# A change to a kernel

A Trainium2 kernel in Tile for eight cores. Each change is traced through the code before it is run; then its result is given, and at the end why.

## The inputs

From the reference program:

~~~python
kernel_name = 'mk_conv_attn_hybrid_d2_conv_nchw256_8f0463'
~~~

The reference program's inputs, by name, type and shape, before any split over the cores:

~~~text
x: bfloat16 [8, 256, 32, 32]
L0_conv_q_w: bfloat16 [256, 256]
L0_conv_kv_w: bfloat16 [512, 256]
L0_conv_proj_w: bfloat16 [256, 256]
L0_conv_proj_b: bfloat16 [256]
L0_conv_norm_w: bfloat16 [256]
L0_conv_norm_b: bfloat16 [256]
L0_conv_global_tokens: bfloat16 [256]
L0_conv_ln1_w: bfloat16 [1]
L0_conv_ln1_b: bfloat16 [1]
L0_conv_gqk_w: bfloat16 [512, 256]
L0_conv_gqk_b: bfloat16 [512]
L0_conv_dconv_w: bfloat16 [4, 256, 1, 3, 3]
L0_conv_dconv_b: bfloat16 [4, 256]
L1_attn_Wq: bfloat16 [256, 256]
L1_attn_bq: bfloat16 [256]
L1_attn_Wk: bfloat16 [256, 256]
L1_attn_bk: bfloat16 [256]
L1_attn_Wv: bfloat16 [256, 256]
L1_attn_bv: bfloat16 [256]
L1_ffn_Wr: bfloat16 [256, 8]
L1_ffn_br: bfloat16 [8]
L1_ffn_W1: bfloat16 [8, 256, 256]
L1_ffn_b1: bfloat16 [8, 256]
L1_ffn_g1: bfloat16 [8, 256]
L1_ffn_be1: bfloat16 [8, 256]
L1_ffn_m1: bfloat16 [8, 256]
L1_ffn_v1: bfloat16 [8, 256]
L1_ffn_W2: bfloat16 [8, 256, 256]
L1_ffn_b2: bfloat16 [8, 256]
L1_ffn_g2: bfloat16 [8, 256]
L1_ffn_be2: bfloat16 [8, 256]
L1_ffn_m2: bfloat16 [8, 256]
L1_ffn_v2: bfloat16 [8, 256]
L1_ffn_Wo: bfloat16 [8, 256, 256]
L1_ffn_bo: bfloat16 [8, 256]
~~~

## The kernel

This version passes the check below. Parts that the changes do not touch are left out, as marked.

~~~python
from contextlib import ExitStack
import concourse.tile as tile
import concourse.bass as bass
from concourse import mybir
F = mybir.dt.float32
B = mybir.dt.bfloat16
ACT = mybir.ActivationFunctionType
ALU = mybir.AluOpType
AX = mybir.AxisListType
ET = mybir.EngineType
NK = 1426
NKP = 1440
LOFF = [0, 1024, 1280, 1401]
LDIM = [32, 16, 11, 5]
POFF = [0, 1156, 1480, 1649]
PTOT = 1698
def input_shard_spec():
    return {"x": (("core_a", "core_b", "hbm"), None, None, None)}
def kernel(tc, ins, outs):
    nc = tc.nc
    V, S, G, T = nc.vector, nc.scalar, nc.gpsimd, nc.tensor
    SC0 = 32 ** -0.5
    SC1 = 256 ** -0.5
    LIM = 36.0
    PRI = 600
    with tc.sbuf_pool(name="sb", bufs=1) as sb, tc.sbuf_pool(name="wk", bufs=3) as wk, ExitStack() as ctx, ExitStack() as ctx_ps, tc.tile_pool(name="dr", bufs=1, space=bass.MemoryType.DRAM) as dr:
        at_ctx = tc.sbuf_pool(name="at", bufs=1)
        at = at_ctx.__enter__()
        tmp_ctx = tc.sbuf_pool(name="tmp", bufs=1)
        tmp = tmp_ctx.__enter__()
        def mk(shape, dt, name):
            return sb.tile(shape, dt, name=name)
        def ma(shape, dt, name):
            return at.tile(shape, dt, name=name)
        def mt(shape, dt, name):
            return tmp.tile(shape, dt, name=name)
        def load(eng, shape, src, name, mk=mk):
            t = mk(shape, B, name)
            eng.dma_start(out=t[:], in_=src)
            return t
        def loadt(eng, shape, src, name):
            return load(eng, shape, src, name, mt)
        x = ma([128, 2, 1024], B, "x")
        xin = ins["x"][0].rearrange("(a p) h w -> a p (h w)", p=128)
        ln1b = load(nc.gpsimd, [128, 1], ins["L0_conv_ln1_b"].rearrange("(a c) -> a c", a=1).to_broadcast([128, 1]), "ln1b")
        nc.sync.dma_start(out=x[:, 0, :], in_=xin[0])
        nc.scalar.dma_start(out=x[:, 1, :], in_=xin[1])
        kvw = loadt(nc.sync, [128, 4, 256], ins["L0_conv_kv_w"].rearrange("(a p) c -> p a c", p=128), "kvw")
        qw = loadt(nc.scalar, [128, 2, 256], ins["L0_conv_q_w"].rearrange("(a p) c -> p a c", p=128), "qw")
        dwv = mk([128, 2, 36], B, "dwv")
        for a in range(2):
            (nc.sync, nc.scalar)[a].dma_start(out=dwv[:, a, :].rearrange("p (l t) -> p l t", l=4),
                                in_=ins["L0_conv_dconv_w"].rearrange("l (a p) o kh kw -> a p l (o kh kw)", p=128)[a])
        dcr = load(nc.sync, [4, 256], ins["L0_conv_dconv_b"][:, :], "dcr")
        nw = load(nc.sync, [128, 2], ins["L0_conv_norm_w"].rearrange("(a p) -> p a", p=128), "nw")
        projw = loadt(nc.sync, [128, 2, 256], ins["L0_conv_proj_w"].rearrange("(a p) c -> p a c", p=128), "projw")
        wq = load(nc.sync, [128, 2, 256], ins["L1_attn_Wq"].rearrange("(a p) c -> p a c", p=128), "wq")
        wkk = load(nc.sync, [128, 2, 256], ins["L1_attn_Wk"].rearrange("(a p) c -> p a c", p=128), "wkk")
        wv = load(nc.sync, [128, 2, 256], ins["L1_attn_Wv"].rearrange("(a p) c -> p a c", p=128), "wv")
        nb = load(nc.sync, [128, 2], ins["L0_conv_norm_b"].rearrange("(a p) -> p a", p=128), "nb")
        projb = load(nc.sync, [1, 256], ins["L0_conv_proj_b"].rearrange("(a c) -> a c", a=1), "projb")
        bq = load(nc.sync, [128, 2], ins["L1_attn_bq"].rearrange("(a p) -> p a", p=128), "bq")
        bv = load(nc.sync, [1, 256], ins["L1_attn_bv"].rearrange("(a c) -> a c", a=1), "bv")
        br = load(nc.sync, [1, 8], ins["L1_ffn_br"].rearrange("(a c) -> a c", a=1), "br")
        gqkw = mt([128, 2, 2, 256], B, "gqkw")
        gqkb = mk([128, 2, 2], B, "gqkb")
        for a in range(2):
            for hh in range(4):
                r0 = (a * 4 + hh) * 64
                nc.sync.dma_start(out=gqkw[32 * hh:32 * hh + 32, a, :, :],
                                  in_=ins["L0_conv_gqk_w"][r0:r0 + 64, :].rearrange("(t j) c -> j t c", t=2))
                nc.sync.dma_start(out=gqkb[32 * hh:32 * hh + 32, a, :],
                                  in_=ins["L0_conv_gqk_b"][r0:r0 + 64].rearrange("(t j) -> j t", t=2))
        prm = mt([8, 10, 256], B, "prm")
        for i, k in enumerate(["b1", "g1", "be1", "m1", "v1", "b2", "g2", "be2", "m2", "v2"]):
            nc.sync.dma_start(out=prm[:, i, :], in_=ins["L1_ffn_" + k][:, :])
        wr = load(nc.sync, [128, 2, 8], ins["L1_ffn_Wr"].rearrange("(a p) e -> p a e", p=128), "wr")
        bo = load(nc.sync, [8, 256], ins["L1_ffn_bo"][:, :], "bo")
        w1 = load(nc.sync, [128, 8, 2, 256], ins["L1_ffn_W1"].rearrange("e (a p) h -> p e a h", p=128), "w1")
        w2 = load(nc.sync, [128, 8, 2, 256], ins["L1_ffn_W2"].rearrange("e (a p) h -> p e a h", p=128), "w2")
        wo = load(nc.sync, [128, 8, 2, 256], ins["L1_ffn_Wo"].rearrange("e (a p) h -> p e a h", p=128), "wo")
        eps5 = mk([128, 1], F, "eps5")
        V.memset(eps5[:], 1e-5)
        eps3 = mk([128, 1], F, "eps3")
        V.memset(eps3[:], 1e-3)
        gm = mk([128, 16, 8], F, "gm")
        G.memset(gm[:], 0.125)
        G.affine_select(out=gm[:], in_=gm[:], compare_op=ALU.is_ge, fill=0.0, base=0,
                        pattern=[[-8, 16], [0, 8]], channel_multiplier=1)
        G.affine_select(out=gm[:], in_=gm[:], compare_op=ALU.is_ge, fill=0.0, base=7,
                        pattern=[[8, 16], [0, 8]], channel_multiplier=-1)
        ident = mk([128, 128], B, "ident")
        identf = mk([128, 128], F, "identf")
        for t in (ident, identf):
            V.memset(t[:], 0.0)
            G.affine_select(out=t[:], in_=t[:], compare_op=ALU.not_equal, fill=1.0, base=0,
                            pattern=[[-1, 128]], channel_multiplier=1)
        i32 = mk([128, 32], B, "i32")
        for g in range(4):
            V.tensor_copy(i32[32 * g:32 * g + 32, :], ident[32 * g:32 * g + 32, 32 * g:32 * g + 32])
        kp = mt([128, 4, PTOT], B, "kp")
        for l in range(4):
            d = LDIM[l]
            w = d + 2
            v = kp[:, :, POFF[l]:POFF[l] + w * w]
            rows = v.rearrange("p m (y x) -> p m y x", x=w)
            G.memset(rows[:, :, 0:w:w - 1, :], 0.0)
            G.memset(v[:, :, w - 1:w - 1 + w * (d + 1)].rearrange("p m (y x) -> p m y x", x=w)[:, :, :, 0:2], 0.0)
        pk = mk([128, 4, 256], B, "pk")
        V.memset(pk[:], -1.0 / 256)
        for c in range(4):
            G.affine_select(out=pk[32 * c:32 * c + 32], in_=pk[32 * c:32 * c + 32], compare_op=ALU.not_equal,
                            fill=1.0 - 1.0 / 256, base=-(c % 2) * 128, pattern=[[-32, 4], [1, 256]],
                            channel_multiplier=-1)
        ones32 = mk([128, 32], B, "ones32")
# ... lines 116 to 118 left out
        X = mt([128, 4, NKP], B, "X")
# ... lines 120 to 135 left out
        gl = mk([128, 1], F, "gl")
        with tc.manual_schedule(engines={ET.Activation}):
            S.activation(gl[:], ln1b[:], ACT.Gelu)
            tbl = S.preload_act_table_set("natural_log_exp_and_others")
        def after_tbl(i):
            tc.add_manual_dep(i.ins, tbl.ins.name, mybir.DependencyInfo(
                mybir.DependencyClass.NoSync, mybir.DependencyReason.DATA), reason="act table")
            return i
        def rsqrt(out, in_, eps, tmp):
            after_tbl(S.activation(tmp, in_, ACT.Ln, bias=eps))
            S.activation(out, tmp, ACT.Exp, scale=-0.5)
        xn = mt([128, 2, 1024], B, "xn")
        qT = ma([128, 2, 1024], B, "qT")
        khat = ma([128, 2, NKP], B, "khat")
        vhat = ma([128, 11, 256], B, "vhat")
        att = ma([128, 2, 1024], B, "att")
        msb = mk([128, 2, 256], B, "msb")
        xb = ma([128, 8, 256], F, "xb")
        wvT = mk([128, 2, 256], B, "wvT")
        amat = mk([128, 2, 256], B, "amat")
        qb = mk([128, 2], F, "qb")
        bvb = mk([128, 256], F, "bvb")
        brb = mk([128, 8], F, "brb")
        c1 = mk([128, 2, 2, 8], F, "c1")
        with tc.psum_pool(name="pa", bufs=6, reuse_waits="tile") as pa, \
                tc.psum_pool(name="pm", bufs=2, reuse_waits="tile") as pm_:
            def ps(dt=F):
                return pa.tile([128, 512], dt, name="mm")
            def pq(dt=F):
                return pm_.tile([128, 512], dt, name="mi")
            ei = [0]
            def evac(out, in_):
                ei[0] += 1
                if ei[0] % 5 in (0, 2):
                    V.tensor_copy(out, in_)
                else:
                    S.copy(out, in_)
            st = mk([128, 2, 2, 6], F, "st")
            mv = mk([128, 2, 2], F, "mv")
            for a in range(2):
                for i in range(2):
                    V.bn_stats(st[:, a, i, :], x[:, a, 512 * i:512 * i + 512])
                V.bn_aggr(mv[:, a, :], st[:, a].rearrange("p i s -> p (i s)"))
            ex = mk([128, 2, 2], F, "ex")
            V.tensor_copy(ex[:, 0, :], mv[:, :, 0])
            V.tensor_tensor(ex[:, 1, :], mv[:, :, 0], mv[:, :, 0], ALU.mult)
            V.tensor_tensor(ex[:, 1, :], ex[:, 1, :], mv[:, :, 1], ALU.add)
            gp = ps()
            T.matmul(gp[:, 0:4], gm[:].rearrange("p a b -> p (a b)"), ex[:].rearrange("p a b -> p (a b)"),
                     start=True, stop=True)
            gs = mk([128, 4], F, "gs")
            V.tensor_copy(gs[:], gp[:, 0:4])
            gv = mk([128, 2], F, "gv")
            V.tensor_tensor(gv[:], gs[:, 0:2], gs[:, 0:2], ALU.mult)
            V.tensor_tensor(gv[:], gs[:, 2:4], gv[:], ALU.subtract)
            grs = mk([128, 2], F, "grs")
            rsqrt(grs[:], gv[:], eps5[:], gv[:])
            gnm = mk([128, 2], F, "gnm")
            V.scalar_tensor_tensor(gnm[:], gs[:, 0:2], -1.0, grs[:], ALU.mult, ALU.mult)
            for a in range(2):
                xn_last = V.tensor_scalar(xn[:, a, :], x[:, a, :], grs[:, a:a + 1], gnm[:, a:a + 1], ALU.mult, ALU.add)
            behind_xn = ExitStack()
            behind_xn.enter_context(tc.issue_after(xn_last.ins))
            pjT = mt([128, 2, 256], B, "pjT")
            pjp = mt([128, 2, 8, 32], B, "pjp")
            xt = mt([128, 8, 256], B, "xt")
            def misc_xt():
                for t in range(4):
                    p = pq(B)
                    for k in range(4):
                        T.transpose(p[:, 128 * k:128 * k + 128], x[:, k % 2, 256 * t + 128 * (k // 2):256 * t + 128 * (k // 2) + 128], ident[:])
                    S.copy(xt[:, 2 * t:2 * t + 2, :].rearrange("p t c -> p (t c)"), p[:])
            misc_xt()
            kvwT = mt([128, 2, 512], B, "kvwT")
            qwT = mt([128, 2, 256], B, "qwT")
            for kc in range(2):
                p = ps(B)
                for m in range(4):
                    T.transpose(p[:, 128 * m:128 * m + 128], kvw[:, m, 128 * kc:128 * kc + 128], ident[:])
                S.copy(kvwT[:, kc, :], p[:])
            for kc in range(2):
                p = ps(B)
                for m in range(2):
                    T.transpose(p[:, 128 * m:128 * m + 128], qw[:, m, 128 * kc:128 * kc + 128], ident[:])
                S.copy(qwT[:, kc, :].rearrange("p (h d) -> p d h", h=8),
                       p[:, 0:256].rearrange("p (d h) -> p d h", h=8))
            dv4 = dwv[:].rearrange("p a (l t) -> p a l t", l=4)
            V.tensor_scalar(dv4[:, :, :, 4:5], dv4[:, :, :, 4:5], 1.0, None, ALU.add)
            dg = mt([128, 72, 32], B, "dg")
            for l in range(4):
                for a in range(2):
                    o = a * 36 + l * 9
                    V.tensor_tensor(dg[:, o:o + 9, :], i32[:].unsqueeze(1).to_broadcast([128, 9, 32]),
                                    dwv[:, a, 9 * l:9 * l + 9].unsqueeze(2).to_broadcast([128, 9, 32]), ALU.mult)
            p = pq()
            for c in range(4):
                for g in range(4):
                    o = (c % 2) * 128 + g * 32
                    T.matmul(p[32 * c:32 * c + 32, 4 * g:4 * g + 4], dcr[0:4, o:o + 32], ident[0:4, 0:4],
                             start=True, stop=True, tile_position=(0, 32 * c), skip_group_check=True)
            dcbf = mk([128, 4, 4], F, "dcbf")
            V.tensor_copy(dcbf[:].rearrange("p g l -> p (g l)"), p[:, 0:16])
            nws = mk([128, 2], F, "nws")
            V.tensor_scalar(nws[:], nw[:], SC0, None, ALU.mult)
            behind_xn.close()
            xp = mt([128, 2, 402], B, "xp")
            xv = x[:].rearrange("p a (y x) -> p (a y) x", x=32)
            def add(o, a, b):
                G.tensor_tensor(o, a, b, ALU.add)
            def pool11(o, i, sl):
                mid, ends = sl(o, 1, 10, 1), sl(o, 0, 11, 10)
                add(mid, sl(i, 2, 27, 3), sl(i, 3, 28, 3))
                add(mid, mid, sl(i, 4, 29, 3))
                add(mid, mid, sl(i, 5, 30, 3))
                add(ends, sl(i, 0, 30, 29), sl(i, 1, 31, 29))
                add(ends, ends, sl(i, 2, 32, 29))
                G.tensor_scalar(ends, ends, 4.0 / 3, 0.0, ALU.mult, ALU.add)
            def pool5(o, i, h, sl):
                lo, mid, hi = sl(o, 0, 2, 1), sl(o, 2, 3, 1), sl(o, 3, 5, 1)
                add(lo, sl(h, 0, 4, 3), sl(h, 1, 5, 3))
                add(lo, lo, sl(h, 2, 6, 3))
                add(lo, lo, sl(i, 6, 13, 6))
                add(hi, sl(h, 10, 14, 3), sl(h, 11, 15, 3))
                add(hi, hi, sl(h, 12, 16, 3))
                add(hi, hi, sl(i, 19, 26, 6))
                add(mid, sl(h, 6, 7, 1), sl(h, 7, 8, 1))
                add(mid, mid, sl(h, 8, 9, 1))
                add(mid, mid, sl(h, 9, 10, 1))
                G.tensor_scalar(mid, mid, 7.0 / 8, 0.0, ALU.mult, ALU.add)
            def slx(t, a, b, s):
                return t[:, :, a:b:s]
            def sly(t, a, b, s):
                return t[:, :, a:b:s, :]
            h2s = mt([128, 64, 16], F, "h2s")
            o2 = mt([128, 2, 16, 16], F, "o2")
            h11 = mt([128, 64, 11], F, "h11")
            o11 = mt([128, 2, 11, 11], F, "o11")
            h5 = mt([128, 64, 5], F, "h5")
            h5p = mt([128, 2, 16, 5], F, "h5p")
            o5 = mt([128, 2, 5, 5], F, "o5")
            add(h2s[:], xv[:, :, 0:32:2], xv[:, :, 1:32:2])
            h2v = h2s[:].rearrange("p (a y) x -> p a y x", a=2)
# ... lines 278 to 284 left out
            grl = mk([128, 3, 2], F, "grl")
            for i, n in enumerate((4, 16, 49)):
                V.tensor_scalar(grl[:, i, :], grs[:], 1.0 / n, None, ALU.mult)
            for i, (t, off, d) in enumerate(((o2, 0, 16), (o11, 256, 11), (o5, 377, 5))):
                for a in range(2):
                    G.tensor_scalar(xp[:, a, off:off + d * d], t[:, a].rearrange("p i j -> p (i j)"),
                                    grl[:, i, a:a + 1], gnm[:, a:a + 1], ALU.mult, ALU.add)
            def padded(l, m):
                d = LDIM[l]
                return kp[:, m, POFF[l]:POFF[l] + (d + 2) * (d + 2)].rearrange("p (y x) -> p y x", x=d + 2)
            for n in range(2):
                for m in range(4):
                    p = ps()
                    for kc in range(2):
                        T.matmul(p[:], kvwT[:, kc, 128 * m:128 * m + 128], xn[:, kc, 512 * n:512 * n + 512],
                                 start=kc == 0, stop=kc == 1)
                    evac(padded(0, m)[:, 1 + 16 * n:17 + 16 * n, 1:33], p[:].rearrange("p (y x) -> p y x", x=32))
            for m in range(2):
                for n in range(2):
# ... lines 304 to 307 left out
                    if n:
                        V.tensor_scalar(qT[:, m, 512 * n:512 * n + 512], p[:], nws[:, m:m + 1], None, ALU.mult)
                    else:
                        S.activation(qT[:, m, 512 * n:512 * n + 512], p[:], ACT.Copy, scale=nws[:, m:m + 1])
            fg = [True]
            PS = [ps]
            def conv_taps(l, y0, ny, pg, t0, t1):
                d = LDIM[l]
                for tap in range(t0, t1):
                    dy, dx = tap // 3, tap % 3
                    for c in range(4):
                        for g in pg:
                            T.matmul(pg[g][32 * c:32 * c + 32, 0:ny * d],
                                     dg[32 * g:32 * g + 32, (c % 2) * 36 + l * 9 + tap, :],
                                     padded(l, c)[32 * g:32 * g + 32, y0 + dy:y0 + dy + ny, dx:dx + d],
                                     start=tap == 0, stop=tap == 8, tile_position=(32 * g, 32 * c))
                if t1 < 9:
                    return
                for g in pg:
                    o = LOFF[l] + y0 * d
                    if not fg[0] or g % 2:
                        V.tensor_scalar(X[:, g, o:o + ny * d], pg[g][:, 0:ny * d], dcbf[:, g, l:l + 1], None, ALU.add)
                    else:
                        S.activation(X[:, g, o:o + ny * d], pg[g][:, 0:ny * d], ACT.Identity, bias=dcbf[:, g, l:l + 1])
            def conv_items(l, y0, ny, gs_, step):
                pg = {}
                def piece(t0):
                    if t0 == 0:
                        for g in gs_:
                            pg[g] = PS[0]()
                    conv_taps(l, y0, ny, pg, t0, t0 + step)
                return [lambda t0=t0: piece(t0) for t0 in range(0, 9, step)]
            def conv(l, y0, ny):
                for f in conv_items(l, y0, ny, range(4), 9):
                    f()
            kc_ = mt([128, 2, NKP], B, "kc_")
            sq = mt([128, 2, NKP], B, "sq")
            rk = mt([128, NKP], B, "rk")
            lnk = mt([128, 512], F, "lnk")
            vst = mk([128, 12, 6], F, "vst")
            vmv = mk([128, 12, 2], F, "vmv")
            vraw = mt([128, 12, 256], B, "vraw")
            xl = mt([128, 4, 4, 32], B, "xl")
            vrs = mk([128, 12], F, "vrs")
            vln = mk([128, 12], F, "vln")
            def kv_k(n0, n1, ms=(0, 1)):
                w = n1 - n0
                for m in ms:
                    p = PS[0]()
                    for g in range(4):
                        T.matmul(p[:, 0:w], pk[0:64, g, 128 * m:128 * m + 128], X[0:64, g, n0:n1],
                                 start=g == 0, stop=g == 3)
                    if fg[0] and m:
                        S.copy(kc_[:, m, n0:n1], p[:, 0:w])
                    else:
                        V.tensor_copy(kc_[:, m, n0:n1], p[:, 0:w])
                    eng = V if fg[0] else G
                    eng.tensor_tensor(sq[:, m, n0:n1], kc_[:, m, n0:n1], kc_[:, m, n0:n1], ALU.mult)
            def kv_v(j):
                p = PS[0]()
                for g in range(4):
                    if j < 11:
                        lhs = X[64:128, g, 128 * j:128 * j + 128]
                    else:
                        lhs = xl[64:128, g].rearrange("p r k -> p (r k)")
                    T.matmul(p[:, 0:256], lhs, pk[64:128, g, :], start=g == 0, stop=g == 3)
                if fg[0]:
                    S.copy(vraw[:, j, :], p[:, 0:256])
                else:
                    V.tensor_copy(vraw[:, j, :], p[:, 0:256])
                V.bn_stats(vst[:, j, :], vraw[:, j, :])
                V.bn_aggr(vmv[:, j, :], vst[:, j, :])
            def kv_r(n0, n1):
                w = n1 - n0
                p = PS[0]()
                for m in range(2):
                    T.matmul(p[:, 0:w], avg[:], sq[:, m, n0:n1], start=m == 0, stop=m == 1)
                rsqrt(rk[:, n0:n1], p[:, 0:w], eps5[:], lnk[:, 0:w])
                for m in range(2):
                    V.tensor_tensor(khat[:, m, n0:n1], kc_[:, m, n0:n1], rk[:, n0:n1], ALU.mult)
            after_v = [None]
            def kv_vr(j0, j1):
                rsqrt(vrs[:, j0:j1], vmv[:, j0:j1, 1], eps5[:], vln[:, j0:j1])
                for j in range(j0, min(j1, 11)):
                    after_v[0] = G.tensor_scalar(vhat[:, j, :], vraw[:, j, :], vrs[:, j:j + 1], 0.0, ALU.mult, ALU.add)
            def misc_pj():
                for a in range(2):
                    G.tensor_copy(pjp[:, a], projw[:, a, :].rearrange("p (w h) -> p h w", h=8))
                for kc in range(2):
                    p = pq(B)
                    for m in range(2):
                        T.transpose(p[:, 128 * m:128 * m + 128],
                                    pjp[:, m, 4 * kc:4 * kc + 4, :].rearrange("p h w -> p (h w)"), ident[:])
                        T.transpose(p[:, 256 + 128 * m:384 + 128 * m], wv[:, m, 128 * kc:128 * kc + 128], ident[:])
                    S.copy(pjT[:, kc, :], p[:, 0:256])
                    S.copy(wvT[:, kc, :], p[:, 256:512])
            def misc_am():
                for m in range(2):
                    p = pq()
                    for a in range(2):
                        T.matmul(p[:, 0:256], wq[:, a, 128 * m:128 * m + 128], wkk[:, a, :], start=a == 0, stop=a == 1)
                    S.copy(amat[:, m, :], p[:, 0:256])
                    p = pq()
                    for a in range(2):
                        T.matmul(p[:, 0:1], wkk[:, a, 128 * m:128 * m + 128], bq[:, a:a + 1], start=a == 0, stop=a == 1)
                    V.tensor_copy(qb[:, m:m + 1], p[:, 0:1])
                p = pq()
                T.matmul(p[:, 0:256], onesrow[:], bv[:], start=True, stop=True)
                S.copy(bvb[:], p[:, 0:256])
                p = pq()
                T.matmul(p[:, 0:8], onesrow[:], br[:], start=True, stop=True)
                V.tensor_copy(brb[:], p[:, 0:8])
            misc_pj()
            misc_am()
            def kv_pooled(m):
                p = PS[0]()
                for kc in range(2):
                    T.matmul(p[:, 0:402], kvwT[:, kc, 128 * m:128 * m + 128], xp[:, kc, :], start=kc == 0, stop=kc == 1)
                for l in range(1, 4):
                    d = LDIM[l]
                    o = LOFF[l] - 1024
                    S.copy(padded(l, m)[:, 1:d + 1, 1:d + 1], p[:, o:o + d * d].rearrange("p (y x) -> p y x", x=d))
            conv(0, 0, 16)
            kv_k(0, 512)
            for j in range(4):
                kv_v(j)
            kv_r(0, 512)
            kv_vr(0, 4)
            qmx = mk([128, 1], F, "qmx")
            V.tensor_reduce(qmx[:], qT[:].rearrange("p m n -> p (m n)"), AX.X, ALU.max, apply_absolute_value=True)
            p = pq()
            T.transpose(p[0:1, 0:128], qmx[:], identf[:])
            qm1 = mk([1, 1], F, "qm1")
            V.tensor_reduce(qm1[:], p[0:1, 0:128], AX.X, ALU.max)
            qok = mk([1, 1], F, "qok")
            V.tensor_scalar(qok[:], qm1[:], LIM / (16.0 * 32 ** 0.5), None, ALU.is_le)
            p = pq()
            T.matmul(p[:, 0:1], onesrowf[:], qok[:], start=True, stop=True)
            qokb = mk([128, 1], F, "qokb")
            V.tensor_copy(qokb[:], p[:, 0:1])
            hm = mk([128, 4], F, "hm")
            V.tensor_scalar(hm[:], bm[:, 0:128:32], qokb[:], None, ALU.mult)
            qM = ma([128, 2, 4, 1024], B, "qM")
            for m in range(2):
                for h in range(4):
                    (V, G)[m].tensor_scalar(qM[:, m, h, :], qT[:, m, :], hm[:, h:h + 1], 0.0, ALU.mult, ALU.add)
            for m in range(4):
                kv_pooled(m)
            conv(0, 16, 16)
            s8 = [mk([8, 256], F, "s8%d" % L) for L in range(2)]
            for L in range(2):
                rsqrt(s8[L][:], prm[:, 5 * L + 4, :], eps3[0:8, :], s8[L][:])
        pS = ctx_ps.enter_context(tc.psum_pool(name="pS", bufs=2, reuse_waits="tile"))
        pN = ctx_ps.enter_context(tc.psum_pool(name="pN", bufs=1, reuse_waits="tile"))
        pb = ctx_ps.enter_context(tc.psum_pool(name="pb", bufs=2, reuse_waits="tile"))
        def pq(dt=F):
            return pb.tile([128, 512], dt, name="bg")
        fg[0] = False
        PS[0] = pq
        pk0 = [mt([128, 512], F, "kvw"), mt([128, 512], F, "kvwT")]
        pk1, pk2 = mt([128, 2, 512], F, "h2s"), mt([128, 2, 512], F, "xn")
        part = [[pk0[0][:], pk0[1][:]], [pk1[:, 0, :], pk1[:, 1, :]], [pk2[:, 0, :], pk2[:, 1, :]]]
        def scores0(qh, quad, j, i):
            q0 = 512 * qh
            if j == 11:
                if i:
                    return []
                s = pS.tile([128, 2, 512], F, name="S")
                T.matmul(s[:, 0, :], kbd[:, quad, :], qT[:, quad, q0:q0 + 512], start=True, stop=True)
                return [s]
            s = pS.tile([128, 2, 512], F, name="S")
            for h in (2 * i, 2 * i + 1):
                T.matmul(s[:, h % 2, :], khat[:, quad, 128 * j:128 * j + 128], qM[:, quad, h, q0:q0 + 512],
                         start=True, stop=True)
            return [s]
        def attention(blocks):
            steps = [(qh, quad, j, j0, j1) for qh, quad, j0, j1 in blocks for j in range(j0, j1)]
            nsp = scores0(*steps[0][:3], 0) + scores0(*steps[0][:3], 1)
            for i, (qh, quad, j, j0, j1) in enumerate(steps):
                sp = nsp
                pp = [wk.tile([128, 2, 512], B, name="P", bufs=6) for _ in sp]
# ... lines 489 to 497 left out
                if j == j0:
                    num = pN.tile([128, 512], F, name="num")
                    den = pN.tile([128, 512], F, name="den")
# ... lines 501 to 519 left out
                rd = wk.tile([128, 512], F, name="rd", bufs=1)
                ns = wk.tile([128, 512], F, name="ns", bufs=1)
# ... lines 522 to 535 left out
        att_gen = attention([(0, 0, 0, 8), (0, 1, 0, 8), (1, 0, 0, 8), (0, 0, 8, 12), (0, 1, 8, 12), (1, 0, 8, 12), (1, 1, 0, 12)])
        def run(n, items):
            done = 0
            for k in range(1, n + 1):
                todo = 0
                while done + todo < len(items) and done + todo < len(items) * k / n:
                    todo += 1
                next(att_gen, None)
                for f in items[done:done + todo]:
                    if f:
                        f()
                done += todo
        def chain(g, n):
            return [lambda: next(g, None)] * n
        def do(f, *a):
            return lambda: f(*a)
        def last_keys_x():
            for g in range(4):
                V.tensor_copy(xl[64:128, g], X[64:128, g, 1408:1440].unsqueeze(1).to_broadcast([64, 4, 32]))
        def last_keys():
            for quad in range(2):
                for h in range(4):
                    V.tensor_scalar(kbd[32 * h:32 * h + 32, quad, 32 * h:32 * h + 32],
                                    khat[32 * h:32 * h + 32, quad, 1408:1440], qokb[32 * h:32 * h + 32, :], None, ALU.mult)
                    G.tensor_scalar(vbd[32 * h:32 * h + 32, quad, 32 * h:32 * h + 32],
                                    vraw[32 * h:32 * h + 32, 11, quad * 128 + 32 * h:quad * 128 + 32 * h + 32],
                                    vrs[32 * h:32 * h + 32, 11:12], 0.0, ALU.mult, ALU.add)
        sd = [None, None]
        def misc_bn():
            cc8 = [mt([8, 256], F, "cc8%d" % L) for L in range(2)]
            for L in range(2):
                pb_, pgm, pbe, pm, pv = [prm[:, 5 * L + i, :] for i in range(5)]
                G.tensor_tensor(s8[L][:], s8[L][:], pgm, ALU.mult)
                G.tensor_tensor(cc8[L][:], pb_, pm, ALU.subtract)
                G.tensor_tensor(cc8[L][:], cc8[L][:], s8[L][:], ALU.mult)
                G.tensor_tensor(cc8[L][:], cc8[L][:], pbe, ALU.add)
            yield
            yield
            for L in range(2):
                p = pq()
                for a in range(2):
                    T.transpose(p[:, 8 * a:8 * a + 8], cc8[L][:, 128 * a:128 * a + 128], identf[0:8, 0:8])
                V.tensor_copy(c1[:, L].rearrange("p a e -> p (a e)"), p[:, 0:16])
            yield
        def fold_bn(L, eh):
            w = (w1, w2)[L]
            if eh == 0:
                sd[L] = dr.tile([8, 256], F, name="sd%d" % L)
                nc.sync.dma_start(out=sd[L][:], in_=s8[L][:])
            sbc = mk([128, 4, 256], F, "sbc")
            nc.sync.dma_start(out=sbc[:], in_=sd[L][4 * eh:4 * eh + 4, :].unsqueeze(0).to_broadcast([128, 4, 256]))
            with tc.issue_after(after_v[0].ins):
                for a in range(2):
                    G.tensor_tensor(w[:, 4 * eh:4 * eh + 4, a, :], w[:, 4 * eh:4 * eh + 4, a, :], sbc[:], ALU.mult)
        manual = tc.manual_schedule(engines={ET.PE})
        manual.__enter__()
        run(3, [do(kv_k, 512, 1024, (0,)), do(kv_k, 512, 1024, (1,)), do(kv_v, 4), do(kv_v, 5), do(kv_r, 512, 1024),
                do(kv_v, 6), do(kv_v, 7), do(kv_vr, 4, 8)])
        items = []
        for (l, ny) in ((1, 16), (2, 11), (3, 5)):
            for gg in ((0, 1), (2, 3)):
                items += conv_items(l, 0, ny, gg, 3)
        items += [last_keys_x, do(kv_k, 1024, 1440, (0,)), do(kv_k, 1024, 1440, (1,)), do(kv_v, 8), do(kv_v, 9),
                  do(kv_r, 1024, 1440), do(kv_v, 10), do(kv_v, 11), do(kv_vr, 8, 12), last_keys]
        bn = chain(misc_bn(), 3) + [do(fold_bn, L, eh) for L in range(2) for eh in range(2)]
        for i, f in enumerate(bn):
            items.insert(2 + 3 * i, f)
        run(20, items)
        rsum = mk([128, 2, 2], F, "rsum")
        wqk = mk([128, 2, 2], F, "wqk")
        nbb = mk([128, 2, 128], B, "nbb")
        biasb = mk([128, 256], F, "biasb")
        nwf = mk([128, 2], F, "nwf")
        msw = mk([128, 2, 256], B, "msw")
        def misc_wat():
            V.tensor_reduce(rsum[:], gqkw[:], AX.X, ALU.add)
            V.scalar_tensor_tensor(wqk[:], rsum[:], gl[:], gqkb[:], ALU.mult, ALU.add)
            dk = [mk([128, 32], F, "dk%d" % a) for a in range(2)]
            for a in range(2):
                V.tensor_scalar(dk[a][:], i32[:], wqk[:, a, 1:2], None, ALU.mult)
            V.tensor_copy(nbb[:], nb[:].unsqueeze(2).to_broadcast([128, 2, 128]))
            V.tensor_copy(nwf[:], nw[:])
            yield
            wbd, wbT = [], []
            for a in range(2):
                p = pq()
                T.matmul(p[:, 0:32], bm[:], dk[a][:], start=True, stop=True)
                dots = mk([128, 32], F, "dots%d" % a)
                V.tensor_scalar(dots[:], p[:, 0:32], wqk[:, a, 0:1], SC0, ALU.mult, ALU.mult)
                nmx = mk([128, 1], F, "nmx%d" % a)
                V.tensor_reduce(nmx[:], dots[:], AX.X, ALU.max, negate=True)
                wa = mk([128, 32], F, "wa%d" % a)
                wsum = mk([128, 1], F, "wsum%d" % a)
                S.activation(wa[:], dots[:], ACT.Exp, bias=nmx[:])
                V.tensor_reduce(wsum[:], wa[:], AX.X, ALU.add)
                V.reciprocal(wsum[:], wsum[:])
                wbd.append(mk([128, 4, 32], B, "wbd%d" % a))
                V.scalar_tensor_tensor(wbd[a][:], bm[:].rearrange("p (h w) -> p h w", h=4), wsum[:],
                                       wa[:].unsqueeze(1).to_broadcast([128, 4, 32]), ALU.mult, ALU.mult)
            yield
            yield
            for a in range(2):
                p = pq(B)
                T.transpose(p[:, 0:128], wbd[a][:].rearrange("p h w -> p (h w)"), ident[:])
                wbT.append(mk([128, 128], B, "wbT%d" % a))
                V.tensor_copy(wbT[a][:], p[:, 0:128])
            yield
            for a in range(2):
                p = pq()
                T.matmul(p[:, 0:256], wbT[a][:], pjT[:, a, :], start=True, stop=True)
                V.tensor_copy(msb[:, a, :], p[:, 0:256])
                V.tensor_scalar(msw[:, a, :], msb[:, a, :], nwf[:, a:a + 1], None, ALU.mult)
            yield
            p = pq()
            for a in range(2):
                T.matmul(p[:, 0:256], nbb[:, a, :], msb[:, a, :], start=a == 0, stop=False)
            T.matmul(p[:, 0:256], onesrow[:], projb[:], start=False, stop=True)
            V.tensor_copy(biasb[:], p[:, 0:256])
            yield
        def misc_xb():
            for t in range(8):
                G.tensor_tensor(xb[:, t, :], xt[:, t, :], biasb[:], ALU.add)
        run(12, chain(misc_wat(), 7) + [misc_xb])
        tmp_ctx.__exit__(None, None, None)
        late = ctx.enter_context(tc.sbuf_pool(name="late", bufs=1, side="right", reuse_waits="tile"))
        def ml(shape, dt, name):
            return late.tile(shape, dt, name=name)
        l1_ctx = ExitStack()
        t2b = ml([128, 8, 256], B, "t2b")
        uT = ml([128, 2, 1024], B, "uT")
        lg = ml([128, 64], F, "lg")
        lga = ml([128, 8, 64], F, "lga")
        l1 = l1_ctx.enter_context(tc.sbuf_pool(name="l1", bufs=1, reuse_waits="tile"))
        def m1(shape, dt, name):
            return l1.tile(shape, dt, name=name)
        x1 = m1([128, 8, 256], F, "x1")
        x1b = m1([128, 8, 256], F, "x1b")
        that = m1([128, 8, 256], B, "that")
# ... lines 674 to 678 left out
        PT = m1([128, 8, 1024], B, "PT")
# ... lines 680 to 687 left out
        def proj(h, i):
            t = 4 * h + 2 * i
            p = pq()
            for k in range(2):
                for a in range(2):
# ... lines 693 to 700 left out
        def norm(src, h, quick):
            hs = slice(4 * h, 4 * h + 4)
            rsqrt(rs8[:, hs], mv8[:, hs, 1], eps5[:], ln8[:, hs])
            V.scalar_tensor_tensor(nm8[:, hs], mv8[:, hs, 0], -1.0, rs8[:, hs], ALU.mult, ALU.mult)
            for k in range(4):
                t = 4 * h + k
                if k % 2 == 0:
                    V.tensor_scalar(that[:, t, :], src[:, t, :], mv8[:, t, 0:1], rs8[:, t:t + 1], ALU.subtract, ALU.mult)
                elif quick:
                    S.activation(that[:, t, :], src[:, t, :], ACT.Identity, scale=rs8[:, t:t + 1], bias=nm8[:, t:t + 1])
                else:
                    G.tensor_scalar(that[:, t, :], src[:, t, :], rs8[:, t:t + 1], nm8[:, t:t + 1], ALU.mult, ALU.add)
        def transp(dst, h, quick):
            for a in range(2):
                p = pq(B)
                for k in range(4):
                    T.transpose(p[:, 128 * k:128 * k + 128], that[:, 4 * h + k, 128 * a:128 * a + 128], ident[:])
                if quick and a:
                    S.copy(dst[:, a, 512 * h:512 * h + 512], p[:])
                else:
                    V.tensor_copy(dst[:, a, 512 * h:512 * h + 512], p[:])
        def queries(h, quick, ms=(0, 1)):
            hs = slice(512 * h, 512 * h + 512)
            for m in ms:
                p = pq()
                for a in range(2):
                    T.matmul(p[:], amat[:, a, 128 * m:128 * m + 128], tT[:, a, hs], start=a == 0, stop=a == 1)
                if quick and m:
                    S.activation(qpT[:, m, hs], p[:], ACT.Identity, bias=qb[:, m:m + 1])
                else:
                    V.tensor_scalar(qpT[:, m, hs], p[:], qb[:, m:m + 1], None, ALU.add)
                (V if quick else G).tensor_tensor(sq1[:, m, :], qpT[:, m, hs], qpT[:, m, hs], ALU.mult)
        def query_bound(h):
            p = pq()
            for m in range(2):
                T.matmul(p[:], avg[:], sq1[:, m, :], start=m == 0, stop=m == 1)
            V.tensor_reduce(qn1[:, h:h + 1], p[:], AX.X, ALU.max)
            V.tensor_scalar(scl[:, h:h + 1], qn1[:, h:h + 1], LIM * LIM / 256.0, SC1, ALU.is_le, ALU.mult)
        def values(h, i, quick):
            t = 4 * h + 2 * i
            p = pq()
            for k in range(2):
                for a in range(2):
                    T.matmul(p[:, 256 * k:256 * k + 256], tT[:, a, 128 * (t + k):128 * (t + k) + 128], wvT[:, a, :],
                             start=a == 0, stop=a == 1)
            o, i_ = vaug[:, t:t + 2, 0:256], p[:].rearrange("p (t c) -> p t c", t=2)
            if quick and i:
                S.copy(o, i_)
            else:
                V.tensor_copy(o, i_)
        def scores(tp, n):
            s = pS.tile([128, 2, 512], F, name="S")
            for i in range(2):
                t = 2 * tp + i
                for a in range(2):
                    T.matmul(s[:, i, :], tT[:, a, 128 * t:128 * t + 128], qpT[:, a, 512 * n:512 * n + 512],
                             start=a == 0, stop=a == 1)
            S.activation(PT[:, 2 * tp:2 * tp + 2, 512 * n:512 * n + 512], s[:], ACT.Exp, scale=scl[:, n:n + 1])
        def pv(t):
            p = pN.tile([128, 512], F, name=("num", "den")[t % 2])
            for k in range(8):
                T.matmul(p[:, 0:257], PT[:, k, 128 * t:128 * t + 128], vaug[:, k, :], start=k == 0, stop=k == 7)
            rd = wk.tile([128, 1], F, name="rd1", bufs=3)
            V.reciprocal(rd[:], p[:, 256:257])
            V.scalar_tensor_tensor(t2[:, t, :], p[:, 0:256], rd[:], x1b[:, t, :], ALU.mult, ALU.add)
            V.bn_stats(st8[:, t, :], t2[:, t, :])
            V.bn_aggr(mv8[:, t, :], st8[:, t, :])
            G.tensor_scalar(t2b[:, t, :], t2[:, t, :], 1.0, 0.0, ALU.mult, ALU.add)
        def logits(h):
            p = pq()
            for k in range(4):
                t = 4 * h + k
                for a in range(2):
                    T.matmul(p[:, 8 * k:8 * k + 8], uT[:, a, 128 * t:128 * t + 128], wr[:, a, :], start=a == 0, stop=a == 1)
            V.tensor_copy(lg[:, 32 * h:32 * h + 32], p[:, 0:32])
        items = [None, do(proj, 0, 0), do(proj, 0, 1), do(norm, x1, 0, False), None, None, None, do(transp, tT, 0, False),
                 None, do(queries, 0, False, (0,)), do(queries, 0, False, (1,)), do(values, 0, 0, False),
                 do(values, 0, 1, False), do(query_bound, 0)]
# ... lines 779 to 812 left out
        ctx_ps.close()
        ffn = ctx.enter_context(tc.sbuf_pool(name="ffn", bufs=1, reuse_waits="tile"))
        def m2(shape, dt, name):
            return ffn.tile(shape, dt, name=name)
# ... lines 817 to 820 left out
        with tc.psum_pool(name="pF", bufs=8, reuse_waits="tile") as pF:
            def psf(dt=F):
                return pF.tile([128, 512], dt, name="mm")
            def layers12(n):
                n0 = 512 * n
                for e in range(8):
                    hb = ffn.tile([128, 2, 512], B, name="h1", bufs=3)
# ... lines 828 to 858 left out
            wd = dr.tile([8, 1024], B, name="wd")
# ... lines 860 to 897 left out
~~~

## The check

Each version is built for the chip and then run in the instruction-level simulator with its race detector on. The run must end, and the outputs must be finite and agree with the reference within bounds. A version can fail by a data race, a semaphore race, a deadlock, NaN or inf, wrong values, a read of memory that it has not written, or a refusal by the build. The simulator fills memory that was never written with NaN and refuses most reads of bytes that still belong to an earlier tile. Tile gives a tile its slot at its first write; tiles of one tag take their slots in the order in which the code first writes them, while other ready work may be reordered; a deadlock over slots is found when the kernel is built. The race detector takes semaphore waits and drains, with what follows from them, as order. Queue order serves between TensorE's matmuls and transposes, except in the row-tile case below; on another engine it does not order a compute instruction's write after an earlier compute instruction's read, whatever the distance. It also counts as data races, when nothing orders them, two engines on one PSUM bank and 32-partition quadrant, reads included; two matmuls from different row tiles of one tiling mode into one bank and quadrant; and two Pool instructions in which different Q7 cores both read or both write the same 16 partitions, the cores being counted from each operand's start partition. A wait on an engine's compute instruction covers its earlier compute instructions. Most reads of SBUF or PSUM bytes last written under another tensor's name are refused, padding included.

## Change 1, to the kernel above

~~~diff
--- before.py
+++ after.py
@@ -96,8 +96,6 @@
             G.affine_select(out=t[:], in_=t[:], compare_op=ALU.not_equal, fill=1.0, base=0,
                             pattern=[[-1, 128]], channel_multiplier=1)
         i32 = mk([128, 32], B, "i32")
-        for g in range(4):
-            V.tensor_copy(i32[32 * g:32 * g + 32, :], ident[32 * g:32 * g + 32, 32 * g:32 * g + 32])
         kp = mt([128, 4, PTOT], B, "kp")
         for l in range(4):
             d = LDIM[l]
@@ -163,6 +161,8 @@
                 return pa.tile([128, 512], dt, name="mm")
             def pq(dt=F):
                 return pm_.tile([128, 512], dt, name="mi")
+            order = tc.manual_schedule(engines={ET.PE})
+            order.__enter__()
             ei = [0]
             def evac(out, in_):
                 ei[0] += 1
@@ -170,6 +170,16 @@
                     V.tensor_copy(out, in_)
                 else:
                     S.copy(out, in_)
+            pjT = mt([128, 2, 256], B, "pjT")
+            pjp = mt([128, 2, 8, 32], B, "pjp")
+            xt = mt([128, 8, 256], B, "xt")
+            def misc_xt(ts):
+                for t in ts:
+                    p = pq(B)
+                    for k in range(4):
+                        T.transpose(p[:, 128 * k:128 * k + 128], x[:, k % 2, 256 * t + 128 * (k // 2):256 * t + 128 * (k // 2) + 128], ident[:])
+                    S.copy(xt[:, 2 * t:2 * t + 2, :].rearrange("p t c -> p (t c)"), p[:])
+            misc_xt((0, 1))
             st = mk([128, 2, 2, 6], F, "st")
             mv = mk([128, 2, 2], F, "mv")
             for a in range(2):
@@ -196,16 +206,7 @@
                 xn_last = V.tensor_scalar(xn[:, a, :], x[:, a, :], grs[:, a:a + 1], gnm[:, a:a + 1], ALU.mult, ALU.add)
             behind_xn = ExitStack()
             behind_xn.enter_context(tc.issue_after(xn_last.ins))
-            pjT = mt([128, 2, 256], B, "pjT")
-            pjp = mt([128, 2, 8, 32], B, "pjp")
-            xt = mt([128, 8, 256], B, "xt")
-            def misc_xt():
-                for t in range(4):
-                    p = pq(B)
-                    for k in range(4):
-                        T.transpose(p[:, 128 * k:128 * k + 128], x[:, k % 2, 256 * t + 128 * (k // 2):256 * t + 128 * (k // 2) + 128], ident[:])
-                    S.copy(xt[:, 2 * t:2 * t + 2, :].rearrange("p t c -> p (t c)"), p[:])
-            misc_xt()
+            misc_xt((2, 3))
             kvwT = mt([128, 2, 512], B, "kvwT")
             qwT = mt([128, 2, 256], B, "qwT")
             for kc in range(2):
@@ -221,6 +222,8 @@
                        p[:, 0:256].rearrange("p (d h) -> p d h", h=8))
             dv4 = dwv[:].rearrange("p a (l t) -> p a l t", l=4)
             V.tensor_scalar(dv4[:, :, :, 4:5], dv4[:, :, :, 4:5], 1.0, None, ALU.add)
+            for g in range(4):
+                V.tensor_copy(i32[32 * g:32 * g + 32, :], ident[32 * g:32 * g + 32, 32 * g:32 * g + 32])
             dg = mt([128, 72, 32], B, "dg")
             for l in range(4):
                 for a in range(2):
@@ -377,6 +380,7 @@
                     V.tensor_copy(vraw[:, j, :], p[:, 0:256])
                 V.bn_stats(vst[:, j, :], vraw[:, j, :])
                 V.bn_aggr(vmv[:, j, :], vst[:, j, :])
+            khat_last = [None]
             def kv_r(n0, n1):
                 w = n1 - n0
                 p = PS[0]()
@@ -384,7 +388,7 @@
                     T.matmul(p[:, 0:w], avg[:], sq[:, m, n0:n1], start=m == 0, stop=m == 1)
                 rsqrt(rk[:, n0:n1], p[:, 0:w], eps5[:], lnk[:, 0:w])
                 for m in range(2):
-                    V.tensor_tensor(khat[:, m, n0:n1], kc_[:, m, n0:n1], rk[:, n0:n1], ALU.mult)
+                    khat_last[0] = V.tensor_tensor(khat[:, m, n0:n1], kc_[:, m, n0:n1], rk[:, n0:n1], ALU.mult)
             after_v = [None]
             def kv_vr(j0, j1):
                 rsqrt(vrs[:, j0:j1], vmv[:, j0:j1, 1], eps5[:], vln[:, j0:j1])
@@ -392,7 +396,7 @@
                     after_v[0] = G.tensor_scalar(vhat[:, j, :], vraw[:, j, :], vrs[:, j:j + 1], 0.0, ALU.mult, ALU.add)
             def misc_pj():
                 for a in range(2):
-                    G.tensor_copy(pjp[:, a], projw[:, a, :].rearrange("p (w h) -> p h w", h=8))
+                    V.tensor_copy(pjp[:, a], projw[:, a, :].rearrange("p (w h) -> p h w", h=8))
                 for kc in range(2):
                     p = pq(B)
                     for m in range(2):
@@ -417,8 +421,6 @@
                 p = pq()
                 T.matmul(p[:, 0:8], onesrow[:], br[:], start=True, stop=True)
                 V.tensor_copy(brb[:], p[:, 0:8])
-            misc_pj()
-            misc_am()
             def kv_pooled(m):
                 p = PS[0]()
                 for kc in range(2):
@@ -426,13 +428,12 @@
                 for l in range(1, 4):
                     d = LDIM[l]
                     o = LOFF[l] - 1024
-                    S.copy(padded(l, m)[:, 1:d + 1, 1:d + 1], p[:, o:o + d * d].rearrange("p (y x) -> p y x", x=d))
+                    V.tensor_copy(padded(l, m)[:, 1:d + 1, 1:d + 1], p[:, o:o + d * d].rearrange("p (y x) -> p y x", x=d))
             conv(0, 0, 16)
+            misc_pj()
             kv_k(0, 512)
             for j in range(4):
                 kv_v(j)
-            kv_r(0, 512)
-            kv_vr(0, 4)
             qmx = mk([128, 1], F, "qmx")
             V.tensor_reduce(qmx[:], qT[:].rearrange("p m n -> p (m n)"), AX.X, ALU.max, apply_absolute_value=True)
             p = pq()
@@ -441,6 +442,10 @@
             V.tensor_reduce(qm1[:], p[0:1, 0:128], AX.X, ALU.max)
             qok = mk([1, 1], F, "qok")
             V.tensor_scalar(qok[:], qm1[:], LIM / (16.0 * 32 ** 0.5), None, ALU.is_le)
+            rest = conv_items(0, 16, 16, range(4), 3)
+            rest[0]()
+            kv_r(0, 512)
+            kv_vr(0, 4)
             p = pq()
             T.matmul(p[:, 0:1], onesrowf[:], qok[:], start=True, stop=True)
             qokb = mk([128, 1], F, "qokb")
@@ -451,12 +456,16 @@
             for m in range(2):
                 for h in range(4):
                     (V, G)[m].tensor_scalar(qM[:, m, h, :], qT[:, m, :], hm[:, h:h + 1], 0.0, ALU.mult, ALU.add)
-            for m in range(4):
-                kv_pooled(m)
-            conv(0, 16, 16)
+            rest[1]()
+            rest[2]()
+            misc_am()
+            behind_k = ExitStack()
+            behind_k.enter_context(tc.issue_after(khat_last[0].ins))
             s8 = [mk([8, 256], F, "s8%d" % L) for L in range(2)]
             for L in range(2):
                 rsqrt(s8[L][:], prm[:, 5 * L + 4, :], eps3[0:8, :], s8[L][:])
+            behind_k.close()
+            order.__exit__(None, None, None)
         pS = ctx_ps.enter_context(tc.psum_pool(name="pS", bufs=2, reuse_waits="tile"))
         pN = ctx_ps.enter_context(tc.psum_pool(name="pN", bufs=1, reuse_waits="tile"))
         pb = ctx_ps.enter_context(tc.psum_pool(name="pb", bufs=2, reuse_waits="tile"))
@@ -591,7 +600,7 @@
         manual.__enter__()
         run(3, [do(kv_k, 512, 1024, (0,)), do(kv_k, 512, 1024, (1,)), do(kv_v, 4), do(kv_v, 5), do(kv_r, 512, 1024),
                 do(kv_v, 6), do(kv_v, 7), do(kv_vr, 4, 8)])
-        items = []
+        items = [do(kv_pooled, m) for m in range(4)]
         for (l, ny) in ((1, 16), (2, 11), (3, 5)):
             for gg in ((0, 1), (2, 3)):
                 items += conv_items(l, 0, ny, gg, 3)
@@ -608,6 +617,8 @@
         nwf = mk([128, 2], F, "nwf")
         msw = mk([128, 2, 256], B, "msw")
         def misc_wat():
+            behind_k = ExitStack()
+            behind_k.enter_context(tc.issue_after(khat_last[0].ins))
             V.tensor_reduce(rsum[:], gqkw[:], AX.X, ALU.add)
             V.scalar_tensor_tensor(wqk[:], rsum[:], gl[:], gqkb[:], ALU.mult, ALU.add)
             dk = [mk([128, 32], F, "dk%d" % a) for a in range(2)]
@@ -615,6 +626,7 @@
                 V.tensor_scalar(dk[a][:], i32[:], wqk[:, a, 1:2], None, ALU.mult)
             V.tensor_copy(nbb[:], nb[:].unsqueeze(2).to_broadcast([128, 2, 128]))
             V.tensor_copy(nwf[:], nw[:])
+            behind_k.close()
             yield
             wbd, wbT = [], []
             for a in range(2):
~~~

### Trace

1. The hunks, in order.
- `i32` copies leave their place after `ident`.
- `order = tc.manual_schedule(engines={ET.PE})` now covers the TensorE work of the first PSUM phase (`pa` 6 slots, `pm_` 2 slots).
- `pjT`, `pjp`, `xt` are named earlier. `misc_xt` takes a list, `(0, 1)` before the statistics and `(2, 3)` after `xn`.
- The `i32` copies reappear after `dv4`, before `dg`.
- `khat_last` records the last VectorE `khat` write.
- The `pjp` copy goes from GpSimd to VectorE.
- `misc_pj` moves behind `conv(0, 0, 16)`, and `misc_am` behind the second convolution.
- The `kv_pooled` evacuation moves from ScalarE to VectorE.
- `conv(0, 16, 16)` becomes three pieces `rest[0..2]`, with `kv_r`, `kv_vr` and the `qok` matmul between them.
- `behind_k` wraps the `s8` rsqrt pair.
- `kv_pooled(0..3)` become the first four entries of `items` for `run(20, items)`, now on tag "bg" of `pb` (2 slots).
- `misc_wat` gets a `behind_k` block.

2. `i32`. Its first reader is `dg`, built by `V.tensor_tensor(dg[:, o:o + 9, :], i32[:]...`. The four copies stand directly above and cover partitions 0-31, 32-63, 64-95 and 96-127. `dk` in `misc_wat` reads much later. All bytes are written first.

3. `misc_xt((0, 1))` reads `x` and `ident`, both written above it. Trips t=0,1 write `xt` 0-3, and t=2,3 write 4-7. Each takes one "mi" tile, evacuated at once by `S.copy`, so two slots suffice. `misc_xb` reads all eight after both calls.

4. Operand rules for the moved engines. `V.tensor_copy(pjp[:, a], ...)` is SBUF to SBUF. `V.tensor_copy(padded(l, m)..., p[...])` reads PSUM in fp32 and writes SBUF. The Trainium skill's PSUM page lets VectorE read PSUM, so both are legal.

5. Does splitting the second half of level 0 exhaust `pa`? `rest[0]()` opens four "mm" tiles, for g=0..3, and holds them until `rest[2]`. Between them, `kv_r` takes one "mm" tile and releases it after the `Ln` activation. That makes 4 + 1 = 5 of 6. The `qok` matmul uses "mi". Before `rest[0]`, the tiles of `kv_k` and `kv_v` are evacuated by instructions already traced. No cycle arises here. Taps 0-2, 3-5 and 6-8 keep `start=tap == 0` and `stop=tap == 8`, and each g has its own bank, so no other group's start clears its bits.

6. The `issue_after` blocks. The instruction in `khat_last[0]` is on VectorE, so edges go only to VectorE instructions. The `s8` block issues ScalarE work and gets none. `misc_wat` starts after `run(20)`, so its anchor is the `khat` write of `kv_r(1024, 1440)`, traced earlier. The edges point backwards and no loop closes.

7. Does the late `kv_pooled` still need a slot that a later tile takes? It reads the first `kvwT`, while `pk0` names a second tile of tag "kvwT" before `run`. A slot passes at the new tile's first write, after the old tile's last access; that write would be a partial sum stored by `attention` (partly left out). The first block has 8 steps, so its end is the eighth step. `run(3)` takes three steps, and `kv_pooled` must be traced within the next few; step 8 gives the count. `xp` has no second tile. `kp` borders were zeroed by `G.memset`.

8. The item list of `run(20)`. It holds 4 `kv_pooled`, 6 groups of 3 convolution pieces (18), and 10 key/value entries: 32 in all. `bn` has 3 + 4 = 7 entries, so the total is 39. With `items.insert(2 + 3 * i, f)` the entries land at 2, 5, 8, 11, 14, 17 and 20. Call pooled P, pieces c, bn B:
 index 0 P0, 1 P1, 2 B0, 3 P2, 4 P3, 5 B1, 6 c0, 7 c1, 8 B2, 9 c2, 10 c3, 11 B3.
 The bounds are 1.95, 3.9, 5.85, 7.8 and 9.75, so k=1 runs 0-1, k=2 runs 2-3, k=3 runs 4-5, k=4 runs 6-7 and k=5 runs 8-9. P3 is traced at k=3, the sixth attention step, before the eighth. Step 7's question closes. All four P precede c0, so the level 1 convolution reads filled `padded(1, c)`.

9. What does B2 do between c1 and c2? `misc_bn` yields twice after the GpSimd arithmetic. B0 runs to the first yield, B1 to the second, and B2 runs
 `p = pq()` and `T.transpose(p[:, 8 * a:8 * a + 8], cc8[L]...)` for L=0 and L=1.
 `pq` is by then the second definition, `pb.tile(..., name="bg")`, from a pool with `bufs=2`.

10. Who holds the "bg" slots at that point? `PS[0] = pq`. For (l=1, gg=(0, 1)), c0 runs `for g in gs_: pg[g] = PS[0]()`, two "bg" tiles, both written by taps 0-2. c1 writes taps 3-5. The last writes (taps 6-8) and the evacuations into `X` come only in c2, because `if t1 < 9: return` ends the earlier pieces. Both slots are therefore occupied through c2.

11. Did the earlier order have the same overlap? Without the four P entries, the list was c0 c1 B0 c2 c3 B1 c4 c5 B2 c6. B2 at index 8 came after c5, which closes the second group, and before c6, which opens the third. Neither slot was held by an open convolution. B0 and B1, which fell inside groups, take no PSUM, and neither does `fold_bn`. The four prepended entries move B2 relative to the pieces by four places, into the middle of the first group.

12. Can the scheduler avoid it by running c2 first? `manual = tc.manual_schedule(engines={ET.PE})` is entered before `run(3)`, so TensorE keeps code order: c1 matmuls, B2 transposes, c2 matmuls. In addition, tiles of tag "bg" are first written in code order. B2's first transpose needs a slot. A slot is released only after all accessors of `pg[0]` or `pg[1]`, including c2's matmuls and the evacuation. Those matmuls stand behind B2's transpose on TensorE. That is a closed cycle: transpose waits for release, release waits for c2, and c2 waits for the transpose. No hidden line of `attention` can release `pg` tiles, since c2 must still write them.

13. Remaining places. The later pieces keep their mutual order. Key/value entries open "bg" tiles only after all groups. SBUF growth is negligible, since the tiles moved are old ones.

14. Weighing. Steps 2 to 8 leave no race, unwritten read or illegal operand in the printed lines. Step 12 gives a slot cycle that holds on every schedule and would be met while the kernel is built, ahead of anything in simulation. The forecast is a deadlock over the two "bg" slots at `misc_bn`'s transposes.

Verdict before the run: it deadlocks (chance of passing: 4 in 100).

### Result

The version deadlocked.

~~~text
concourse.bass_interp.DeadlockException: Deadlock detected!
Tile bg_1229 (needed by I-1230, InstMatmult from kernel.py::586) is waiting for a slot of tag 'bg' (without tag= or offset=, a tile's tag is its name) of pool 'pb' (bufs=2); all of that tag's slots are held by bg_1161, bg_1162.
If the tiles on a line above must be live at the same time, raise bufs= for their tag or give some of them another tag.
Core 0, ins I-1231, InstMatmult from kernel.py::586 deadlocked waiting for instruction I-1230, InstMatmult from kernel.py::586 to start in instruction I-1231
Core 0, ins I-1232, InstTensorCopy from kernel.py::587 deadlocked waiting for instruction I-1231, InstMatmult from kernel.py::586 to complete in instruction I-1232
Core 0, ins I-1232, InstTensorCopy from kernel.py::587 deadlocked waiting for instruction I-1230, InstMatmult from kernel.py::586 to complete in instruction I-1232
Core 0, ins I-1234, InstMatmult from kernel.py::586 deadlocked waiting for instruction I-1230, InstMatmult from kernel.py::586 to start in instruction I-1234
Core 0, ins I-1236, InstTensorCopy from kernel.py::587 deadlocked waiting for instruction I-1230, InstMa
~~~

## Trying a fix

Steps 8 to 12 found this fault. In the message, bg_1229 is the tile of `misc_bn`'s transpose I-1230 at line 586; bg_1161 and bg_1162 fit `pg[0]` and `pg[1]` of the first level 1 group. The four prepended entries need the same offset in `items.insert`.

~~~diff
--- before.py
+++ after.py
@@ -609,5 +609,5 @@
         bn = chain(misc_bn(), 3) + [do(fold_bn, L, eh) for L in range(2) for eh in range(2)]
         for i, f in enumerate(bn):
-            items.insert(2 + 3 * i, f)
+            items.insert(6 + 3 * i, f)
         run(20, items)
         rsum = mk([128, 2, 2], F, "rsum")
~~~

The third `misc_bn` entry lands at index 12, after piece c5 and before c6, so no group holds a "bg" slot there. The other six entries take no PSUM. `kv_pooled` fills indices 0 to 3 and is traced by the fifth attention step, before the eighth. The total stays 39 and no space is added. The remaining risk is a race in the moved work of the first phase, or in left-out lines, that the deadlock hid. Chance of passing: 88 in 100.

The patched version passed the check.

The run confirms the patch for the check; the patched version was not run on a chip. It cures the fault: `misc_bn`'s transposes again stand between the second and third groups of pieces, and no part of the change is lost. Each `bn` entry only comes four entries later in the list. Prepending the pooled entries after the insert loop would give the same list. The change's other hunks passed only together, so none is proven alone.

## Why change 1 failed

The deciding rule: a tile takes its slot at its first write, as the stated check says, and the slot is released only after all of the tile's accessors. With TensorE in code order as well, an entry that takes a "bg" tile may stand between two groups of pieces, but not inside a group that holds both slots.

Before the change these lines were protected only by position. `items.insert(2 + 3 * i, f)` counts from the head of the list, and that head was then the first convolution piece, so the `misc_bn` entry with the transposes followed two whole groups, six pieces. The inserts inside a group were harmless because they take no PSUM.

On a chip. The build stops while the instructions are being ordered, so no program exists and nothing reaches a chip.

The trace in hindsight. The cause was reached before the run. Steps 8 to 12 decided it and hold: the item list, the holders of the two slots and the fixed TensorE order. Step 7 leaned on `attention`, partly left out, for when the reused `kvwT` slot is first written. The deadlock did not test that, but the patched version traces the last `kv_pooled` by the fifth attention step, and the reuse raised no refusal there. The moves weighed in steps 2 to 6 also stand in the patched version, which passed with them together.

To carry over. When entries are prepended to a work list that others are inserted into at fixed indices, recompute what lies on each side of every insertion that takes a tile. Check that no split accumulation group is holding all slots of that tag while TensorE order is fixed.
